# A change to a kernel

A Trainium2 kernel in raw Bass. Each change is traced through the code before it is run; then its result is given, and at the end why.

## The inputs

The reference program's inputs, by name, type and shape:

~~~text
x: float32 [2, 128, 2048]
ctx_4096: float32 [2, 2048, 2048]
L0_xattn_x1_scale: float32 [1]
L0_xattn_x1_zp: float32 [1]
L0_xattn_x2_scale: float32 [1]
L0_xattn_x2_zp: float32 [1]
L0_attn_weight: float32 [2048, 2048]
L0_attn_mask: int32 [2048, 2048]
L0_ffn_gate_t: int32 [7168, 2048]
L0_ffn_up_t: int32 [7168, 2048]
L0_ffn_down_t: int32 [2048, 7168]
L0_ffn_gate_s: float32 [7168]
L0_ffn_up_s: float32 [7168]
L0_ffn_down_s: float32 [2048]
~~~

## The kernel

This version passes the check below.

~~~python
from contextlib import ExitStack
import concourse.bass as bass
from concourse import mybir
P = 128
D = 2048
B = 2
KT = D // P
FF = 7168
FT = FF // P
BANK = 512
NB = D // BANK
BLK = 32
RAW = 8
CONV = 4
EPS = 1e-5
ROUND = 2.0 ** 23
QMAX = 255.0
XSCALE = 2.0 ** 10
ALU = mybir.AluOpType
ACT = mybir.ActivationFunctionType
F32 = mybir.dt.float32
F16 = mybir.dt.float16
I32 = mybir.dt.int32
U8 = mybir.dt.uint8
AXX = mybir.AxisListType.X
CTX_TILES = B * KT
ATT_TILES = 2 * KT
GU_TILES = 2 * FT
EARLY = 4
LATE = 3
CHUNKS = FT // 4
DOWN_TILES = NB * CHUNKS
def perceiver_layer(nc, x, ctx, x1_scale, x1_zp, x2_scale, x2_zp, w_t, mask_t, gate, up, down,
                    gate_s, up_s, down_s, out):
    with ExitStack() as es:
        def sb(name, shape, dt):
            return es.enter_context(nc.sbuf_tensor(name, shape, dt))
        def sem(name):
            return es.enter_context(nc.semaphore(name))
        raw = sb("raw", [P, RAW, D], F32)
        conv = sb("conv", [P, CONV, D], F16)
        X = sb("X", [P, B, D], F32)
        L = sb("L", [P, B, D], F32)
        xt16 = sb("xt16", [P, KT * 2 * B * P], F16)
        q1t = xt16[:, :].rearrange("p (b k s r) -> p b k s r", b=B, k=KT, s=2)
        xnt = xt16[:, :].rearrange("p (k s r) -> p k s r", k=KT, s=2)
        xt32 = sb("xt32", [P, KT, B * P], F32)
        hid = sb("hid", [P, FT, 2, B * P], F16)
        ident = sb("ident", [P, P], F32)
        gate_lo, up_lo, gate_sum, up_sum, silu, h32 = (xt32[:, 2 * n:2 * n + 2, :] for n in range(6))
        gs = sb("gs", [P, FT], F32)
        us = sb("us", [P, FT], F32)
        blk_sum = sb("blk_sum", [P, 2, D // BLK], F32)
        blk_sum_t = sb("blk_sum_t", [P, 2, D // BLK], F32)
        blk_tot = sb("blk_tot", [P, 2, 2], F32)
        blk_on_t = sb("blk_on_t", [P, 2, D // BLK], F32)
        blk_on = sb("blk_on", [P, 2, D // BLK], F32)
        stats = sb("stats", [P, B, NB * 6], F32)
        small = sb("small", [P, 48], F32)
        def col(n):
            return small[:, n:n + 1]
        s1, z1, s2, z2, r1, r2, zc2, dz2, s12, cdz, gmax, umax, gall, uall, fscale, finv, epsc, tmpc = map(col, range(18))
        mean_var = [small[:, 20 + 2 * b:22 + 2 * b] for b in range(B)]
        std = [col(24 + b) for b in range(B)]
        rstd = [col(26 + b) for b in range(B)]
        newt = [col(28 + b) for b in range(B)]
        rowsum = [col(30 + b) for b in range(B)]
        bank = [es.enter_context(nc.psum_tensor(f"bank{n}", [P, BANK], F32)) for n in range(8)]
        scalars_in = sem("scalars_in")
        x_in = [sem(f"x_in{b}") for b in range(B)]
        scales_in = sem("scales_in")
        down_s_in = sem("down_s_in")
        raw_in = [sem(f"raw_in{s}") for s in range(RAW)]
        out_done_early = sem("out_done_early")
        out_done_last = sem("out_done_last")
        ident_ready = sem("ident_ready")
        step = sem("step")
        const_ready = sem("const_ready")
        var_ready = sem("var_ready")
        std_ready = sem("std_ready")
        norm_ready = sem("norm_ready")
        q_affine = sem("q_affine")
        q_ready = sem("q_ready")
        transposed = sem("transposed")
        hi_ready = sem("hi_ready")
        lo_ready = sem("lo_ready")
        fp32_ready = sem("fp32_ready")
        ctx_quantised = sem("ctx_quantised")
        conv_ready = sem("conv_ready")
        early_ready = sem("early_ready")
        conv_used = sem("conv_used")
        sum_done = sem("sum_done")
        mask_read = sem("mask_read")
        mask_step = sem("mask_step")
        weight_ready = sem("weight_ready")
        weight_used = sem("weight_used")
        max_ready = sem("max_ready")
        max_all = sem("max_all")
        scale_ready = sem("scale_ready")
        gate_done = sem("gate_done")
        up_done = sem("up_done")
        gate_lo_ready = sem("gate_lo_ready")
        up_lo_ready = sem("up_lo_ready")
        gate_sum_ready = sem("gate_sum_ready")
        up_sum_ready = sem("up_sum_ready")
        silu_ready = sem("silu_ready")
        prod_ready = sem("prod_ready")
        high_ready = sem("high_ready")
        hidden_ready = sem("hidden_ready")
        down_ready = sem("down_ready")
        down_used = sem("down_used")
        down_row0 = sem("down_row0")
        scaled_sum = sem("scaled_sum")
        out_ready = sem("out_ready")
        down_scale = L[:, 0, :]
        q8 = hid[:, 0:12, :, :].rearrange("p f h r -> p (f h r)").bitcast(U8)
        ctx8 = [q8[:, s * D:(s + 1) * D] for s in range(CONV)]
        x8 = [q8[:, (CONV + b) * D:(CONV + b + 1) * D] for b in range(B)]
        def q1t_at(b, j, h):
            return (bank[4 + j][:, :].rearrange("p (m r) -> p m r", m=4), q1t[:, b, 4 * j:4 * j + 4, h, :])
        def xnt_at(b, j, h):
            return (bank[4 * b + j][:, :].rearrange("p (m r) -> p m r", m=4),
                    xnt[:, 4 * j:4 * j + 4, h, b * P:(b + 1) * P])
        block = es.enter_context(nc.Block())
        @block.sync
        def _(sp):
            for dst, src in ((s1, x1_scale), (z1, x1_zp), (s2, x2_scale), (z2, x2_zp)):
                sp.dma_start(dst, src.partition_broadcast(P)).then_inc(scalars_in, 16)
            for b in range(B):
                sp.dma_start(X[:, b, :], x[b]).then_inc(x_in[b], 16)
            sp.dma_start(gs[:, :], gate_s).then_inc(scales_in, 16)
            sp.dma_start(us[:, :], up_s).then_inc(scales_in, 16)
            def ctx_round(i, first):
                for s in range(RAW):
                    if not first:
                        sp.wait_ge(ctx_quantised, (i - 1) * RAW + s + 1)
                    sp.dma_start(raw[:, s, :], ctx[i * RAW + s]).then_inc(raw_in[s], 16)
            ctx_round(0, True)
            with sp.Fori(1, CTX_TILES // RAW) as i:
                ctx_round(i, False)
            def att_round(i, first):
                for s in range(RAW):
                    pair = i * (RAW // 2) + s // 2
                    if first:
                        sp.wait_ge(ctx_quantised, CTX_TILES - RAW + s + 1)
                    elif s % 2 == 0:
                        sp.wait_ge(mask_read, pair - RAW // 2 + 1)
                    else:
                        sp.wait_ge(weight_used, pair - RAW // 2 + 1)
                    if s % 2 == 0:
                        sp.dma_start(raw[:, s, :].bitcast(I32), mask_t[pair]).then_inc(raw_in[s], 16)
                    else:
                        sp.dma_start(raw[:, s, :], w_t[pair]).then_inc(raw_in[s], 16)
            att_round(0, True)
            with sp.Fori(1, ATT_TILES // RAW) as i:
                att_round(i, False)
            def gu_round(i, first):
                for s in range(RAW):
                    f = i * (RAW // 2) + s // 2
                    if not first:
                        sp.wait_ge(conv_ready, (i - 1) * RAW + (CTX_TILES - EARLY) + s + 1)
                    elif s % 2 == 0:
                        sp.wait_ge(mask_read, KT - RAW // 2 + s // 2 + 1)
                    else:
                        sp.wait_ge(weight_used, KT - RAW // 2 + s // 2 + 1)
                    src = gate[f] if s % 2 == 0 else up[f]
                    sp.dma_start(raw[:, s, :].bitcast(I32), src).then_inc(raw_in[s], 16)
            gu_round(0, True)
            for s in range(RAW):
                f = (RAW + s) // 2
                if s < EARLY:
                    sp.wait_ge(early_ready, s + 1)
                else:
                    sp.wait_ge(conv_ready, CTX_TILES - EARLY + s + 1)
                src = gate[f] if s % 2 == 0 else up[f]
                sp.dma_start(raw[:, s, :].bitcast(I32), src).then_inc(raw_in[s], 16)
            with sp.Fori(2, GU_TILES // RAW) as i:
                gu_round(i, False)
            def down_round(i, first):
                for s in range(RAW):
                    if first:
                        sp.wait_ge(conv_ready, CTX_TILES + GU_TILES - EARLY - RAW + s + 1)
                    else:
                        sp.wait_ge(down_ready, (i - 1) * RAW + s + 1)
                    sp.dma_start(raw[:, s, :].bitcast(I32), down[i * RAW + s]).then_inc(raw_in[s], 16)
            down_round(0, True)
            with sp.Fori(1, DOWN_TILES // RAW) as i:
                down_round(i, False)
            for b in range(B):
                sp.wait_ge(out_ready, (NB - 1) * B + b + 1)
                q = NB - 1
                sp.dma_start(out[b, :, q * BANK:(q + 1) * BANK],
                             X[:, b, q * BANK:(q + 1) * BANK]).then_inc(out_done_last, 16)
            sp.wait_ge(out_done_early, 16 * (NB - 1) * B)
            sp.wait_ge(out_done_last, 16 * B)
        @block.gpsimd
        def _(pool):
            nc.gpsimd.memset(ident[:, :], 0.0).then_inc(ident_ready, 1)
            pool.wait_ge(ident_ready, 1)
            nc.gpsimd.affine_select(out=ident[:, :], in_=ident[:, :], compare_op=ALU.not_equal, fill=1.0,
                                    base=0, pattern=[[-1, P]], channel_multiplier=1).then_inc(ident_ready, 1)
            pool.wait_ge(max_ready, 2)
            nc.gpsimd.partition_all_reduce(small[:, 12:14], small[:, 10:12], P,
                                           bass.bass_isa.ReduceOp.max).then_inc(max_all, 1)
            pool.wait_ge(transposed, 4 * 6)
            pool.dma_start(down_scale, down_s.partition_broadcast(P)).then_inc(down_s_in, 16)
            for q in range(NB - 1):
                for b in range(B):
                    pool.wait_ge(out_ready, q * B + b + 1)
                    pool.dma_start(out[b, :, q * BANK:(q + 1) * BANK],
                                   X[:, b, q * BANK:(q + 1) * BANK]).then_inc(out_done_early, 16)
        @block.tensor
        def _(pe):
            pe.wait_ge(ident_ready, 2)
            def transposes(b, lo_bank, n=None):
                for j in range(NB):
                    if n is not None:
                        pe.wait_ge(norm_ready, n * NB + j + 1)
                    for m in range(4):
                        k = 4 * j + m
                        last = nc.tensor.transpose(bank[lo_bank + j][:, m * P:(m + 1) * P],
                                                   L[:, b, k * P:(k + 1) * P], ident[:, :])
                    last.then_inc(transposed, 1)
            def stage1_bank(b, k, slot, j, start, stop):
                for h in range(2):
                    last = nc.tensor.matmul(bank[4 * b + j][:, :], q1t[:, b, k, h, :],
                                            conv[:, slot, j * BANK:(j + 1) * BANK],
                                            start=start and h == 0, stop=stop and h == 1)
                return last
            def stage1_tile(b, k, slot, start):
                for j in range(NB):
                    last = stage1_bank(b, k, slot, j, start, False)
                last.then_inc(conv_used, 1)
            def stage1(b, between):
                c = b * KT
                pe.wait_ge(conv_ready, c + 1)
                stage1_tile(b, 0, c % CONV, True)
                with pe.Fori(0, 2) as i:
                    for m in range(1, 1 + CONV):
                        pe.wait_ge(conv_ready, i * CONV + (c + m + 1))
                        stage1_tile(b, i * CONV + m, (c + m) % CONV, False)
                between()
                for k in range(1 + 2 * CONV, KT - LATE):
                    pe.wait_ge(conv_ready, c + k + 1)
                    stage1_tile(b, k, (c + k) % CONV, False)
                for j in range(NB):
                    for k in range(KT - LATE, KT):
                        if j == 0:
                            pe.wait_ge(conv_ready, c + k + 1)
                        last = stage1_bank(b, k, (c + k) % CONV, j, False, k == KT - 1)
                        if j == NB - 1:
                            last.then_inc(conv_used, 1)
                        elif k == KT - 1:
                            last.then_inc(sum_done, 1)
            def transpose_q1():
                pe.wait_ge(q_ready, 2)
                transposes(1, 4)
            pe.wait_ge(q_ready, 1)
            transposes(0, 4)
            pe.wait_ge(lo_ready, 4)
            stage1(0, transpose_q1)
            pe.wait_ge(lo_ready, 8)
            stage1(1, lambda: transposes(0, 0, 0))
            def stage2_bank(k, b, j):
                return nc.tensor.matmul(bank[4 * b + j][:, :], xt32[:, k, b * P:(b + 1) * P],
                                        raw[:, (2 * k + 1) % RAW, j * BANK:(j + 1) * BANK],
                                        start=k == 0, stop=k == KT - 1)
            pe.wait_ge(fp32_ready, 4)
            pe.wait_ge(weight_ready, 1)
            for j in range(NB):
                stage2_bank(0, 0, j)
            transposes(1, 4, 1)
            pe.wait_ge(fp32_ready, 8)
            for j in range(NB):
                last = stage2_bank(0, 1, j)
            last.then_inc(weight_used, 1)
            for k in range(1, KT - LATE):
                pe.wait_ge(weight_ready, k + 1)
                for b in range(B):
                    for j in range(NB):
                        last = stage2_bank(k, b, j)
                last.then_inc(weight_used, 1)
            for b in range(B):
                for j in range(NB):
                    for k in range(KT - LATE, KT):
                        if b == 0 and j == 0:
                            pe.wait_ge(weight_ready, k + 1)
                        last = stage2_bank(k, b, j)
                        if b == B - 1 and j == NB - 1:
                            last.then_inc(weight_used, 1)
                        elif k == KT - 1:
                            last.then_inc(sum_done, 1)
                    if b == 1 and j == 1:
                        transposes(0, 0, 2)
            def gate_up_part(j, g, rows):
                for k in range(KT):
                    last = nc.tensor.matmul(bank[2 * j + g][:, :].rearrange("p (h r) -> p h r", h=2)[:, :, rows],
                                            conv[:, (2 * j + g) % CONV, k * P:(k + 1) * P],
                                            xnt[:, k, :, rows],
                                            start=k == 0 and rows.start == 0, stop=k == KT - 1,
                                            skip_group_check=rows.stop - rows.start < B * P)
                return last
            def gate_up(f, j, free):
                for g, done in enumerate((gate_done, up_done)):
                    pe.wait_ge(conv_ready, 2 * f + (CTX_TILES - EARLY + g + 1))
                    if free:
                        pe.wait_ge(gate_sum_ready if g == 0 else up_sum_ready, f - 3)
                    gate_up_part(j, g, slice(0, B * P)).then_inc(done, 1)
            row0, row1 = slice(0, P), slice(P, 2 * P)
            pe.wait_ge(lo_ready, 12)
            for n in range(3):
                pe.wait_ge(early_ready, n + 1)
                gate_up_part(n // 2, n % 2, row0)
            transposes(1, 4, 3)
            pe.wait_ge(lo_ready, 16)
            for n in range(3):
                gate_up_part(n // 2, n % 2, row1).then_inc(gate_done if n % 2 == 0 else up_done, 1)
            pe.wait_ge(early_ready, 4)
            gate_up_part(1, 1, slice(0, B * P)).then_inc(up_done, 1)
            for j in range(2, 4):
                gate_up(j, j, False)
            with pe.Fori(1, FT // 4) as i:
                for j in range(4):
                    gate_up(i * 4 + j, j, True)
            def down_chunk(q, c, n, slot, start, stop):
                pe.wait_ge(down_ready, n + 1)
                for b in range(B):
                    for m in range(4):
                        for h in range(2):
                            last = nc.tensor.matmul(bank[2 * q + b][:, :],
                                                    hid[:, c * 4 + m, h, b * P:(b + 1) * P],
                                                    conv[:, slot, m * BANK:(m + 1) * BANK],
                                                    start=start and m == 0 and h == 0,
                                                    stop=stop and m == 3 and h == 1)
                    if stop and b == 0:
                        last.then_inc(down_row0, 1)
                last.then_inc(down_used, 1)
            pe.wait_ge(hidden_ready, FT - 3)
            for q in range(NB):
                n0 = q * CHUNKS
                down_chunk(q, 0, n0, n0 % CONV, True, False)
                with pe.Fori(0, (CHUNKS - 2) // CONV) as i:
                    for m in range(1, 1 + CONV):
                        down_chunk(q, i * CONV + m, i * CONV + (n0 + m), (n0 + m) % CONV, False, False)
                pe.wait_ge(hidden_ready, FT)
                down_chunk(q, CHUNKS - 1, n0 + CHUNKS - 1, (n0 + CHUNKS - 1) % CONV, False, True)
        @block.scalar
        def _(act):
            def root(n, b):
                act.wait_ge(var_ready, n + 1)
                nc.scalar.activation(std[b], newt[b], ACT.Sqrt).then_inc(std_ready, 1)
            def quantise_affine(b):
                act.wait_ge(q_affine, 2 * b + 1)
                nc.scalar.activation(x8[b], L[:, b, :], ACT.Identity, bias=z1, scale=r1).then_inc(q_affine, 1)
            def high_halves(n, at, b):
                for j in range(NB):
                    act.wait_ge(transposed, n + j + 1)
                    src, to = at(b, j, 0)
                    nc.scalar.activation(to, src, ACT.Copy).then_inc(hi_ready, 1)
            def context_round(i, first=False):
                for s in range(RAW):
                    act.wait_ge(raw_in[s], i * 16 + 16)
                    if not (first and s < CONV):
                        act.wait_ge(conv_ready, i * RAW + (s - CONV + 1))
                    nc.scalar.activation(ctx8[s % CONV], raw[:, s, :], ACT.Identity, bias=z2,
                                         scale=r2).then_inc(ctx_quantised, 1)
            act.wait_ge(const_ready, 1)
            root(0, 0)
            quantise_affine(0)
            high_halves(0, q1t_at, 0)
            context_round(0, True)
            root(1, 1)
            quantise_affine(1)
            context_round(1)
            high_halves(4, q1t_at, 1)
            context_round(2)
            root(2, 0)
            context_round(3)
            def fp32_copies(n, b):
                for j in range(NB):
                    act.wait_ge(transposed, n + j + 1)
                    nc.scalar.activation(xt32[:, 4 * j:4 * j + 4, b * P:(b + 1) * P],
                                         bank[4 * b + j][:, :].rearrange("p (m r) -> p m r", m=4),
                                         ACT.Copy).then_inc(fp32_ready, 1)
            fp32_copies(8, 0)
            root(3, 1)
            fp32_copies(12, 1)
            root(4, 0)
            def early_tile(n):
                act.wait_ge(raw_in[n], 16 * (1 + (CTX_TILES + ATT_TILES) // RAW))
                nc.scalar.activation(conv[:, n, :], raw[:, n, :].bitcast(I32), ACT.Copy).then_inc(early_ready, 1)
            early_tile(0)
            early_tile(1)
            high_halves(16, xnt_at, 0)
            early_tile(2)
            root(5, 1)
            high_halves(20, xnt_at, 1)
            early_tile(3)
            def hidden_act(f, j, free):
                scale = bass.ds(f, 1)
                act.wait_ge(gate_done, f + 1)
                if free:
                    act.wait_ge(gate_sum_ready, f - 1)
                    act.wait_ge(up_sum_ready, f - 1)
                nc.scalar.activation(gate_lo[:, j % 2, :], bank[2 * j][:, B * P:], ACT.Copy).then_inc(gate_lo_ready, 1)
                act.wait_ge(up_done, f + 1)
                nc.scalar.activation(up_lo[:, j % 2, :], bank[2 * j + 1][:, B * P:], ACT.Copy,
                                     scale=us[:, scale]).then_inc(up_lo_ready, 1)
                act.wait_ge(gate_sum_ready, f + 1)
                if free:
                    act.wait_ge(prod_ready, f - 1)
                nc.scalar.activation(silu[:, j % 2, :], gate_sum[:, j % 2, :], ACT.Silu,
                                     scale=gs[:, scale]).then_inc(silu_ready, 1)
            act.wait_ge(scale_ready, 1)
            for j in range(4):
                hidden_act(j, j, j >= 2)
            with act.Fori(1, FT // 4) as i:
                for j in range(4):
                    hidden_act(i * 4 + j, j, True)
            def down_round(i, first):
                for s in range(RAW):
                    act.wait_ge(raw_in[s], i * 16 + 16 * (1 + (CTX_TILES + ATT_TILES + GU_TILES) // RAW))
                    if first and s < CONV:
                        act.wait_ge(gate_done if s % 2 == 0 else up_done, FT - 1 + s // 2)
                    else:
                        act.wait_ge(down_used, i * RAW + (s - CONV + 1))
                    nc.scalar.activation(conv[:, s % CONV, :], raw[:, s, :].bitcast(I32),
                                         ACT.Copy).then_inc(down_ready, 1)
            down_round(0, True)
            with act.Fori(1, DOWN_TILES // RAW) as i:
                down_round(i, False)
        @block.vector
        def _(dve):
            count = [0]
            def then(ins):
                count[0] += 1
                ins.then_inc(step, 1)
                dve.wait_ge(step, count[0])
            vec = nc.vector
            dve.wait_ge(scalars_in, 64)
            vec.reciprocal(r1, s1)
            vec.reciprocal(r2, s2)
            vec.tensor_tensor(s12, s1, s2, ALU.mult)
            then(vec.tensor_scalar(zc2, z2, 0.0, QMAX, ALU.max, ALU.min))
            then(vec.tensor_scalar(zc2, zc2, ROUND, None, ALU.add))
            then(vec.tensor_scalar(zc2, zc2, ROUND, None, ALU.subtract))
            then(vec.tensor_tensor(dz2, z2, zc2, ALU.subtract))
            then(vec.tensor_tensor(cdz, s12, dz2, ALU.mult))
            vec.tensor_copy(tmpc, s12).then_inc(const_ready, 1)
            def stats_of(b, j):
                return vec.bn_stats(stats[:, b, 6 * j:6 * j + 6], X[:, b, j * BANK:(j + 1) * BANK])
            def variance(b):
                then(vec.bn_aggr(mean_var[b], stats[:, b, :]))
                vec.tensor_scalar(newt[b], mean_var[b][:, 1:2], EPS, None, ALU.add).then_inc(var_ready, 1)
            def inverse_root(n, b, scale):
                dve.wait_ge(std_ready, n + 1)
                then(vec.reciprocal(rstd[b], std[b]))
                then(vec.tensor_tensor(std[b], rstd[b], rstd[b], ALU.mult))
                then(vec.tensor_tensor(std[b], std[b], newt[b], ALU.mult))
                then(vec.tensor_scalar(std[b], std[b], -0.5 * scale, 1.5 * scale, ALU.mult, ALU.add))
                then(vec.tensor_tensor(rstd[b], rstd[b], std[b], ALU.mult))
            def normalised(b, cols):
                return vec.tensor_scalar(L[:, b, cols], X[:, b, cols], mean_var[b][:, 0:1], rstd[b],
                                         ALU.subtract, ALU.mult)
            def normalise(n, b, scale):
                inverse_root(n, b, scale)
                for j in range(NB):
                    normalised(b, slice(j * BANK, (j + 1) * BANK)).then_inc(norm_ready, 1)
            def low_halves(n, at, b):
                for j in range(NB):
                    dve.wait_ge(hi_ready, n + j + 1)
                    src, to = at(b, j, 1)
                    high = at(b, j, 0)[1]
                    vec.tensor_tensor(to, src, high, ALU.subtract).then_inc(lo_ready, 1)
            def quantise_x(b):
                dve.wait_ge(x_in[b], 16)
                for j in range(NB):
                    last = stats_of(b, j)
                then(last)
                variance(b)
                inverse_root(b, b, 1.0)
                normalised(b, slice(0, D)).then_inc(q_affine, 1)
                dve.wait_ge(q_affine, 2 * b + 2)
                vec.tensor_scalar(L[:, b, :], x8[b], z1, None, ALU.subtract).then_inc(q_ready, 1)
                dve.wait_ge(q_ready, b + 1)
                then(vec.reduce_sum(rowsum[b], L[:, b, :], AXX))
                then(vec.tensor_tensor(rowsum[b], rowsum[b], cdz, ALU.mult))
                then(vec.tensor_scalar(X[:, b, :], X[:, b, :], rowsum[b], None, ALU.subtract))
            def context_round(i, first, slots=range(RAW)):
                for s in slots:
                    dve.wait_ge(ctx_quantised, i * RAW + (s + 1))
                    if not (first and s < CONV):
                        dve.wait_ge(conv_used, i * RAW + (s - CONV + 1))
                    vec.tensor_scalar(conv[:, s % CONV, :], ctx8[s % CONV], zc2, None,
                                      ALU.subtract).then_inc(conv_ready, 1)
            def residual(n, b, scale, last_done):
                cols = [slice(j * BANK, (j + 1) * BANK) for j in range(NB)]
                added = []
                for j in range(NB + 1):
                    if j < NB:
                        dve.wait_ge(*((sum_done, n + j) if j < NB - 1 or not last_done else last_done))
                        vec.scalar_tensor_tensor(X[:, b, cols[j]], bank[4 * b + j][:, :], scale, X[:, b, cols[j]],
                                                 ALU.mult, ALU.add).then_inc(step, 1)
                        count[0] += 1
                        added.append(count[0])
                    if j > 0:
                        dve.wait_ge(step, added[j - 1])
                        last = stats_of(b, j - 1)
                then(last)
                variance(b)
            quantise_x(0)
            low_halves(0, q1t_at, 0)
            context_round(0, True)
            quantise_x(1)
            context_round(1, False)
            low_halves(4, q1t_at, 1)
            context_round(2, False, range(0, 4))
            residual(1, 0, s12, (conv_used, KT))
            context_round(2, False, range(4, RAW))
            normalise(2, 0, 1.0)
            context_round(3, False)
            def att_pair(k, s):
                u = (s // 2) % 2
                dve.wait_ge(raw_in[s], k[1])
                vec.tensor_reduce(blk_sum[:, u, :],
                                  raw[:, s, :].bitcast(I32).rearrange("p (n c) -> p n c", c=BLK),
                                  AXX, ALU.add).then_inc(mask_read, 1)
                dve.wait_ge(mask_read, k[0] + 1)
                vec.transpose(blk_sum_t[:, u, :], blk_sum[:, u, :]).then_inc(mask_step, 1)
                dve.wait_ge(mask_step, k[0] * 4 + 1)
                vec.tensor_reduce(blk_tot[:, u, :], blk_sum_t[:, u, :].rearrange("p (n c) -> p n c", c=BLK),
                                  AXX, ALU.add).then_inc(mask_step, 1)
                dve.wait_ge(mask_step, k[0] * 4 + 2)
                vec.tensor_scalar(blk_on_t[:, u, :].rearrange("p (n c) -> p n c", c=BLK),
                                  blk_tot[:, u, :].unsqueeze(2).to_broadcast([P, 2, BLK]), 0.0, None,
                                  ALU.is_gt).then_inc(mask_step, 1)
                dve.wait_ge(mask_step, k[0] * 4 + 3)
                vec.transpose(blk_on[:, u, :], blk_on_t[:, u, :]).then_inc(mask_step, 1)
                dve.wait_ge(mask_step, k[0] * 4 + 4)
                dve.wait_ge(raw_in[s + 1], k[1])
                w = raw[:, s + 1, :].rearrange("p (n c) -> p n c", c=BLK)
                vec.tensor_tensor(w, w, blk_on[:, u, :].unsqueeze(2).to_broadcast([P, D // BLK, BLK]),
                                  ALU.mult).then_inc(weight_ready, 1)
            att_pair((0, 16 * (1 + CTX_TILES // RAW)), 0)
            residual(4, 1, s12, (conv_used, 2 * KT))
            normalise(3, 1, 1.0)
            for k in range(1, RAW // 2):
                att_pair((k, 16 * (1 + CTX_TILES // RAW)), 2 * k)
            with dve.Fori(1, ATT_TILES // RAW) as i:
                for s in range(0, RAW, 2):
                    att_pair((i * (RAW // 2) + s // 2, i * 16 + 16 * (1 + CTX_TILES // RAW)), s)
            dve.wait_ge(scales_in, 32)
            vec.tensor_reduce(gmax, gs[:, :], AXX, ALU.max, apply_absolute_value=True).then_inc(max_ready, 1)
            vec.tensor_reduce(umax, us[:, :], AXX, ALU.max, apply_absolute_value=True).then_inc(max_ready, 1)
            dve.wait_ge(max_all, 1)
            then(vec.tensor_scalar(fscale, gall, uall, float(D) ** 2, ALU.mult, ALU.mult))
            then(vec.tensor_scalar(fscale, fscale, 1e-30, 1e30, ALU.max, ALU.min))
            then(vec.tensor_scalar(fscale.bitcast(I32), fscale.bitcast(I32), 0x7F800000, None, ALU.bitwise_and))
            then(vec.tensor_scalar(finv, fscale, 2.0 ** -14, None, ALU.mult))
            then(vec.reciprocal(fscale, finv))
            then(vec.tensor_scalar(gs[:, :], gs[:, :], 1.0 / XSCALE, None, ALU.mult))
            vec.tensor_scalar(us[:, :], us[:, :], fscale, 1.0 / XSCALE, ALU.mult, ALU.mult).then_inc(scale_ready, 1)
            def gate_up_tile(f, i, j, g, free):
                s = 2 * j + g
                dve.wait_ge(raw_in[s], i * 16 + 16 * (1 + (CTX_TILES + ATT_TILES) // RAW))
                if free:
                    dve.wait_ge(gate_done if g == 0 else up_done, f - 1)
                vec.tensor_copy(conv[:, s % CONV, :], raw[:, s, :].bitcast(I32)).then_inc(conv_ready, 1)
            def hidden_tile(f, j):
                dve.wait_ge(gate_lo_ready, f + 1)
                vec.tensor_tensor(gate_sum[:, j % 2, :], bank[2 * j][:, 0:B * P], gate_lo[:, j % 2, :],
                                  ALU.add).then_inc(gate_sum_ready, 1)
                dve.wait_ge(up_lo_ready, f + 1)
                vec.scalar_tensor_tensor(up_sum[:, j % 2, :], bank[2 * j + 1][:, 0:B * P], us[:, bass.ds(f, 1)],
                                         up_lo[:, j % 2, :], ALU.mult, ALU.add).then_inc(up_sum_ready, 1)
                dve.wait_ge(up_sum_ready, f + 1)
                dve.wait_ge(silu_ready, f + 1)
                vec.tensor_tensor(h32[:, j % 2, :], up_sum[:, j % 2, :], silu[:, j % 2, :],
                                  ALU.mult).then_inc(prod_ready, 1)
                dve.wait_ge(prod_ready, f + 1)
                high, low = (hid[:, bass.ds(f, 1), h, :].rearrange("p a r -> p (a r)") for h in range(2))
                vec.tensor_copy(high, h32[:, j % 2, :]).then_inc(high_ready, 1)
                dve.wait_ge(high_ready, f + 1)
                vec.tensor_tensor(low, h32[:, j % 2, :], high, ALU.subtract).then_inc(hidden_ready, 1)
            residual(7, 0, 1.0, None)
            normalise(4, 0, XSCALE)
            low_halves(8, xnt_at, 0)
            residual(11, 1, 1.0, (weight_used, KT))
            normalise(5, 1, XSCALE)
            low_halves(12, xnt_at, 1)
            for j in range(2, 4):
                for g in range(2):
                    gate_up_tile(j, 0, j, g, True)
                hidden_tile(j - 2, j - 2)
            with dve.Fori(1, FT // 4) as i:
                for j in range(4):
                    for g in range(2):
                        gate_up_tile(i * 4 + j, i, j, g, True)
                    hidden_tile(i * 4 + (j - 2), (j - 2) % 4)
            for f in range(FT - 2, FT):
                hidden_tile(f, f % 4)
            dve.wait_ge(down_s_in, 16)
            then(vec.tensor_scalar(down_scale, down_scale, finv, None, ALU.mult))
            for q in range(NB):
                cols = slice(q * BANK, (q + 1) * BANK)
                for b in range(B):
                    if b == 0:
                        dve.wait_ge(down_row0, q + 1)
                    else:
                        dve.wait_ge(down_used, (q + 1) * CHUNKS)
                    part = L[:, 1, b * BANK:(b + 1) * BANK]
                    then(vec.tensor_tensor(part, bank[2 * q + b][:, :], down_scale[:, cols], ALU.mult))
                    vec.tensor_tensor(X[:, b, cols], X[:, b, cols], part, ALU.add).then_inc(out_ready, 1)
def kernel(x, ctx_4096, L0_xattn_x1_scale, L0_xattn_x1_zp, L0_xattn_x2_scale, L0_xattn_x2_zp,
           L0_attn_weight, L0_attn_mask, L0_ffn_gate_t, L0_ffn_up_t, L0_ffn_down_t,
           L0_ffn_gate_s, L0_ffn_up_s, L0_ffn_down_s):
    import numpy as np
    import concourse.bacc as bacc
    from concourse import mybir as mb
    from concourse.bass_utils import run_bass_kernel_spmd
    def tiles_of_up(w):
        w = np.asarray(w).reshape(FT, P, KT, P).transpose(0, 3, 2, 1)
        return np.ascontiguousarray(w).reshape(FT, P, D)
    down = np.asarray(L0_ffn_down_t).T.reshape(CHUNKS, 4, P, NB, BANK).transpose(3, 0, 2, 1, 4)
    data = {
        "x": np.asarray(x),
        "ctx": np.asarray(ctx_4096).reshape(CTX_TILES, P, D),
        "x1_scale": np.asarray(L0_xattn_x1_scale), "x1_zp": np.asarray(L0_xattn_x1_zp),
        "x2_scale": np.asarray(L0_xattn_x2_scale), "x2_zp": np.asarray(L0_xattn_x2_zp),
        "w_t": np.ascontiguousarray(np.asarray(L0_attn_weight).T).reshape(KT, P, D),
        "mask_t": np.ascontiguousarray(np.asarray(L0_attn_mask).T).reshape(KT, P, D),
        "gate": tiles_of_up(L0_ffn_gate_t),
        "up": tiles_of_up(L0_ffn_up_t),
        "down": np.ascontiguousarray(down).reshape(DOWN_TILES, P, D),
        "gate_s": np.ascontiguousarray(np.asarray(L0_ffn_gate_s).reshape(FT, P).T),
        "up_s": np.ascontiguousarray(np.asarray(L0_ffn_up_s).reshape(FT, P).T),
        "down_s": np.asarray(L0_ffn_down_s),
    }
    nc = bacc.Bacc("TRN2", target_bir_lowering=False, num_devices=1)
    args = [nc.dram_tensor(f"in_{name}", a.shape, mb.dt.from_np(a.dtype), kind="ExternalInput").ap()
            for name, a in data.items()]
    out = nc.dram_tensor("out", (B, P, D), mb.dt.float32, kind="ExternalOutput").ap()
    perceiver_layer(nc, *args, out)
    result = run_bass_kernel_spmd(nc, [{f"in_{name}": a for name, a in data.items()}], core_ids=[0])
    return result.results[0]["out"]
~~~

## The check

Each version is built for the chip and then run in the instruction-level simulator with its race detector on. The run must end, and the outputs must be finite and agree with the reference within bounds. A version can fail by a data race, a semaphore race, a deadlock, NaN or inf, wrong values, a read of memory that it has not written, or a refusal by the build. The simulator fills memory that was never written with NaN and refuses most reads of bytes that still belong to an earlier tile. The race detector takes semaphore waits and drains, with what follows from them, as order. Queue order serves between TensorE's matmuls and transposes, except in the row-tile case below; on another engine it does not order a compute instruction's write after an earlier compute instruction's read, whatever the distance. It also counts as data races, when nothing orders them, two engines on one PSUM bank and 32-partition quadrant, reads included; two matmuls from different row tiles of one tiling mode into one bank and quadrant; and two Pool instructions in which different Q7 cores both read or both write the same 16 partitions, the cores being counted from each operand's start partition. A wait on an engine's compute instruction covers its earlier compute instructions. Most reads of SBUF or PSUM bytes last written under another tensor's name are refused, padding included.

## Change 1, to the kernel above

~~~diff
--- before.py
+++ after.py
@@ -10,6 +10,7 @@
 BANK = 512
 NB = D // BANK
 BLK = 32
+NBLK = D // BLK
 RAW = 8
 CONV = 4
 EPS = 1e-5
@@ -19,6 +20,7 @@
 ALU = mybir.AluOpType
 ACT = mybir.ActivationFunctionType
 F32 = mybir.dt.float32
+F32R = mybir.dt.float32r
 F16 = mybir.dt.float16
 I32 = mybir.dt.int32
 U8 = mybir.dt.uint8
@@ -45,16 +47,25 @@
         q1t = xt16[:, :].rearrange("p (b k s r) -> p b k s r", b=B, k=KT, s=2)
         xnt = xt16[:, :].rearrange("p (k s r) -> p k s r", k=KT, s=2)
         xt32 = sb("xt32", [P, KT, B * P], F32)
+        with ExitStack() as scope:
+            def early(name, shape, dt):
+                return scope.enter_context(nc.sbuf_tensor(name, shape, dt))
+            ctx8 = [early(f"ctx8_{s}", [P, D], U8)[:, :] for s in range(CONV)]
+            x8 = [early(f"x8_{b}", [P, D], U8)[:, :] for b in range(B)]
+            w_hi = early("w_hi", [P, D], F32R)
+            w_lo = early("w_lo", [P, D], F32R)
+            xt_hi = early("xt_hi", [P, KT // 2, B * P], F32R)
+            xt_lo = early("xt_lo", [P, KT // 2, B * P], F32R)
         hid = sb("hid", [P, FT, 2, B * P], F16)
         ident = sb("ident", [P, P], F32)
         gate_lo, up_lo, gate_sum, up_sum, silu, h32 = (xt32[:, 2 * n:2 * n + 2, :] for n in range(6))
         gs = sb("gs", [P, FT], F32)
         us = sb("us", [P, FT], F32)
-        blk_sum = sb("blk_sum", [P, 2, D // BLK], F32)
-        blk_sum_t = sb("blk_sum_t", [P, 2, D // BLK], F32)
-        blk_tot = sb("blk_tot", [P, 2, 2], F32)
-        blk_on_t = sb("blk_on_t", [P, 2, D // BLK], F32)
-        blk_on = sb("blk_on", [P, 2, D // BLK], F32)
+        blk_sum = sb("blk_sum", [P, 2 * NBLK], F32)
+        blk_sum_t = sb("blk_sum_t", [P, 2 * NBLK], F32)
+        blk_tot = sb("blk_tot", [P, 4], F32)
+        blk_on_t = sb("blk_on_t", [P, 2 * NBLK], F32)
+        blk_on = sb("blk_on", [P, 2 * NBLK], F32)
         stats = sb("stats", [P, B, NB * 6], F32)
         small = sb("small", [P, 48], F32)
         def col(n):
@@ -93,7 +104,12 @@
         mask_read = sem("mask_read")
         mask_step = sem("mask_step")
         weight_ready = sem("weight_ready")
+        even_masked = sem("even_masked")
+        w_hi_ready = sem("w_hi_ready")
+        group_ready = sem("group_ready")
         weight_used = sem("weight_used")
+        x_hi_ready = sem("x_hi_ready")
+        x_lo_ready = sem("x_lo_ready")
         max_ready = sem("max_ready")
         max_all = sem("max_all")
         scale_ready = sem("scale_ready")
@@ -113,9 +129,8 @@
         scaled_sum = sem("scaled_sum")
         out_ready = sem("out_ready")
         down_scale = L[:, 0, :]
-        q8 = hid[:, 0:12, :, :].rearrange("p f h r -> p (f h r)").bitcast(U8)
-        ctx8 = [q8[:, s * D:(s + 1) * D] for s in range(CONV)]
-        x8 = [q8[:, (CONV + b) * D:(CONV + b + 1) * D] for b in range(B)]
+        def even_tiles(b, j):
+            return bank[4 * b + j][:, :].rearrange("p (m two r) -> p m two r", two=2, r=P)[:, :, 0, :]
         def q1t_at(b, j, h):
             return (bank[4 + j][:, :].rearrange("p (m r) -> p m r", m=4), q1t[:, b, 4 * j:4 * j + 4, h, :])
         def xnt_at(b, j, h):
@@ -138,31 +153,39 @@
             ctx_round(0, True)
             with sp.Fori(1, CTX_TILES // RAW) as i:
                 ctx_round(i, False)
-            def att_round(i, first):
-                for s in range(RAW):
-                    pair = i * (RAW // 2) + s // 2
-                    if first:
-                        sp.wait_ge(ctx_quantised, CTX_TILES - RAW + s + 1)
-                    elif s % 2 == 0:
-                        sp.wait_ge(mask_read, pair - RAW // 2 + 1)
-                    else:
-                        sp.wait_ge(weight_used, pair - RAW // 2 + 1)
-                    if s % 2 == 0:
-                        sp.dma_start(raw[:, s, :].bitcast(I32), mask_t[pair]).then_inc(raw_in[s], 16)
-                    else:
-                        sp.dma_start(raw[:, s, :], w_t[pair]).then_inc(raw_in[s], 16)
-            att_round(0, True)
-            with sp.Fori(1, ATT_TILES // RAW) as i:
-                att_round(i, False)
+            def load_mask(k, s):
+                sp.dma_start(raw[:, s, :].bitcast(I32), mask_t[k]).then_inc(raw_in[s], 16)
+            def load_weights(k, s):
+                sp.dma_start(raw[:, s, :], w_t[k]).then_inc(raw_in[s], 16)
+            for s, (load, k) in enumerate([(load_mask, 0), (load_weights, 0), (load_mask, 1), (load_weights, 1),
+                                           (load_mask, 2), (load_mask, 3), (load_weights, 2), (load_weights, 3)]):
+                sp.wait_ge(ctx_quantised, CTX_TILES - RAW + s + 1)
+                load(k, s)
+            def load_group(g, s, first):
+                sp.wait_ge(mask_read, 2 * g - 3)
+                load_mask(2 * g, s)
+                sp.wait_ge(*((weight_used, 1) if first else (mask_read, 2 * g - 2)))
+                load_mask(2 * g + 1, s + 1)
+                sp.wait_ge(*((mask_read, 2) if first else (group_ready, g - 2)))
+                load_weights(2 * g, s + 2)
+                sp.wait_ge(weight_used, 2 * g - 2)
+                load_weights(2 * g + 1, s + 3)
+            load_group(2, 0, True)
+            load_group(3, 4, False)
+            with sp.Fori(2, ATT_TILES // RAW) as i:
+                load_group(i * 2, 0, False)
+                load_group(i * 2 + 1, 4, False)
             def gu_round(i, first):
                 for s in range(RAW):
                     f = i * (RAW // 2) + s // 2
                     if not first:
                         sp.wait_ge(conv_ready, (i - 1) * RAW + (CTX_TILES - EARLY) + s + 1)
-                    elif s % 2 == 0:
-                        sp.wait_ge(mask_read, KT - RAW // 2 + s // 2 + 1)
+                    elif s % 4 < 2:
+                        sp.wait_ge(mask_read, KT - 4 + 2 * (s // 4) + s % 4 + 1)
+                    elif s % 4 == 2:
+                        sp.wait_ge(group_ready, KT // 2 - 2 + s // 4)
                     else:
-                        sp.wait_ge(weight_used, KT - RAW // 2 + s // 2 + 1)
+                        sp.wait_ge(weight_used, KT - 4 + 2 * (s // 4) + 2)
                     src = gate[f] if s % 2 == 0 else up[f]
                     sp.dma_start(raw[:, s, :].bitcast(I32), src).then_inc(raw_in[s], 16)
             gu_round(0, True)
@@ -262,9 +285,13 @@
             pe.wait_ge(lo_ready, 8)
             stage1(1, lambda: transposes(0, 0, 0))
             def stage2_bank(k, b, j):
-                return nc.tensor.matmul(bank[4 * b + j][:, :], xt32[:, k, b * P:(b + 1) * P],
-                                        raw[:, (2 * k + 1) % RAW, j * BANK:(j + 1) * BANK],
-                                        start=k == 0, stop=k == KT - 1)
+                out, rows, cols = bank[4 * b + j][:, :], slice(b * P, (b + 1) * P), slice(j * BANK, (j + 1) * BANK)
+                if k % 2 == 0 and k > 0:
+                    nc.tensor.matmul(out, xt_hi[:, k // 2, rows], w_hi[:, cols], start=False, stop=False)
+                    nc.tensor.matmul(out, xt_lo[:, k // 2, rows], w_hi[:, cols], start=False, stop=False)
+                    return nc.tensor.matmul(out, xt_hi[:, k // 2, rows], w_lo[:, cols], start=False, stop=False)
+                slot = 2 * k + 1 if k < 2 else 4 * (k // 2 % 2) + 3
+                return nc.tensor.matmul(out, xt32[:, k, rows], raw[:, slot, cols], start=k == 0, stop=k == KT - 1)
             pe.wait_ge(fp32_ready, 4)
             pe.wait_ge(weight_ready, 1)
             for j in range(NB):
@@ -274,17 +301,20 @@
             for j in range(NB):
                 last = stage2_bank(0, 1, j)
             last.then_inc(weight_used, 1)
+            pe.wait_ge(weight_ready, 2)
             for k in range(1, KT - LATE):
-                pe.wait_ge(weight_ready, k + 1)
+                if k == 2:
+                    pe.wait_ge(x_lo_ready, 8)
+                if k % 2 == 0:
+                    pe.wait_ge(group_ready, k // 2)
                 for b in range(B):
                     for j in range(NB):
                         last = stage2_bank(k, b, j)
                 last.then_inc(weight_used, 1)
+            pe.wait_ge(group_ready, KT // 2 - 1)
             for b in range(B):
                 for j in range(NB):
                     for k in range(KT - LATE, KT):
-                        if b == 0 and j == 0:
-                            pe.wait_ge(weight_ready, k + 1)
                         last = stage2_bank(k, b, j)
                         if b == B - 1 and j == NB - 1:
                             last.then_inc(weight_used, 1)
@@ -382,9 +412,20 @@
                     nc.scalar.activation(xt32[:, 4 * j:4 * j + 4, b * P:(b + 1) * P],
                                          bank[4 * b + j][:, :].rearrange("p (m r) -> p m r", m=4),
                                          ACT.Copy).then_inc(fp32_ready, 1)
+                    nc.scalar.activation(xt_hi[:, 2 * j:2 * j + 2, b * P:(b + 1) * P], even_tiles(b, j),
+                                         ACT.Copy).then_inc(x_hi_ready, 1)
             fp32_copies(8, 0)
             root(3, 1)
             fp32_copies(12, 1)
+            def weights_high(g, s, first):
+                act.wait_ge(even_masked, g)
+                if not first:
+                    act.wait_ge(weight_used, 2 * g - 1)
+                nc.scalar.activation(w_hi[:, :], raw[:, s, :], ACT.Copy).then_inc(w_hi_ready, 1)
+            weights_high(1, 6, True)
+            with act.Fori(1, KT // 4) as i:
+                weights_high(i * 2, 2, False)
+                weights_high(i * 2 + 1, 6, False)
             root(4, 0)
             def early_tile(n):
                 act.wait_ge(raw_in[n], 16 * (1 + (CTX_TILES + ATT_TILES) // RAW))
@@ -414,21 +455,27 @@
             act.wait_ge(scale_ready, 1)
             for j in range(4):
                 hidden_act(j, j, j >= 2)
-            with act.Fori(1, FT // 4) as i:
+            with act.Fori(1, FT // 4 - 1) as i:
                 for j in range(4):
                     hidden_act(i * 4 + j, j, True)
-            def down_round(i, first):
+            for j in range(3):
+                hidden_act(FT - 4 + j, j, True)
+            def down_tile(i, s, first):
+                act.wait_ge(raw_in[s], i * 16 + 16 * (1 + (CTX_TILES + ATT_TILES + GU_TILES) // RAW))
+                if first and s < CONV:
+                    act.wait_ge(gate_done if s % 2 == 0 else up_done, FT - 1 + s // 2)
+                else:
+                    act.wait_ge(down_used, i * RAW + (s - CONV + 1))
+                nc.scalar.activation(conv[:, s % CONV, :], raw[:, s, :].bitcast(I32),
+                                     ACT.Copy).then_inc(down_ready, 1)
+            down_tile(0, 0, True)
+            down_tile(0, 1, True)
+            hidden_act(FT - 1, 3, True)
+            for s in range(2, RAW):
+                down_tile(0, s, True)
+            with act.Fori(1, DOWN_TILES // RAW) as i:
                 for s in range(RAW):
-                    act.wait_ge(raw_in[s], i * 16 + 16 * (1 + (CTX_TILES + ATT_TILES + GU_TILES) // RAW))
-                    if first and s < CONV:
-                        act.wait_ge(gate_done if s % 2 == 0 else up_done, FT - 1 + s // 2)
-                    else:
-                        act.wait_ge(down_used, i * RAW + (s - CONV + 1))
-                    nc.scalar.activation(conv[:, s % CONV, :], raw[:, s, :].bitcast(I32),
-                                         ACT.Copy).then_inc(down_ready, 1)
-            down_round(0, True)
-            with act.Fori(1, DOWN_TILES // RAW) as i:
-                down_round(i, False)
+                    down_tile(i, s, False)
         @block.vector
         def _(dve):
             count = [0]
@@ -519,36 +566,62 @@
             context_round(2, False, range(4, RAW))
             normalise(2, 0, 1.0)
             context_round(3, False)
-            def att_pair(k, s):
-                u = (s // 2) % 2
-                dve.wait_ge(raw_in[s], k[1])
-                vec.tensor_reduce(blk_sum[:, u, :],
+            def sum_mask(k, m, s, landed):
+                dve.wait_ge(raw_in[s], landed)
+                vec.tensor_reduce(blk_sum[:, m * NBLK:(m + 1) * NBLK],
                                   raw[:, s, :].bitcast(I32).rearrange("p (n c) -> p n c", c=BLK),
                                   AXX, ALU.add).then_inc(mask_read, 1)
-                dve.wait_ge(mask_read, k[0] + 1)
-                vec.transpose(blk_sum_t[:, u, :], blk_sum[:, u, :]).then_inc(mask_step, 1)
-                dve.wait_ge(mask_step, k[0] * 4 + 1)
-                vec.tensor_reduce(blk_tot[:, u, :], blk_sum_t[:, u, :].rearrange("p (n c) -> p n c", c=BLK),
+                dve.wait_ge(mask_read, k + 1)
+            def blocks_on(n, g):
+                w = n * NBLK
+                vec.transpose(blk_sum_t[:, 0:w], blk_sum[:, 0:w]).then_inc(mask_step, 1)
+                dve.wait_ge(mask_step, g * 4 + 1)
+                vec.tensor_reduce(blk_tot[:, 0:w // BLK], blk_sum_t[:, 0:w].rearrange("p (n c) -> p n c", c=BLK),
                                   AXX, ALU.add).then_inc(mask_step, 1)
-                dve.wait_ge(mask_step, k[0] * 4 + 2)
-                vec.tensor_scalar(blk_on_t[:, u, :].rearrange("p (n c) -> p n c", c=BLK),
-                                  blk_tot[:, u, :].unsqueeze(2).to_broadcast([P, 2, BLK]), 0.0, None,
+                dve.wait_ge(mask_step, g * 4 + 2)
+                vec.tensor_scalar(blk_on_t[:, 0:w].rearrange("p (n c) -> p n c", c=BLK),
+                                  blk_tot[:, 0:w // BLK].unsqueeze(2).to_broadcast([P, w // BLK, BLK]), 0.0, None,
                                   ALU.is_gt).then_inc(mask_step, 1)
-                dve.wait_ge(mask_step, k[0] * 4 + 3)
-                vec.transpose(blk_on[:, u, :], blk_on_t[:, u, :]).then_inc(mask_step, 1)
-                dve.wait_ge(mask_step, k[0] * 4 + 4)
-                dve.wait_ge(raw_in[s + 1], k[1])
-                w = raw[:, s + 1, :].rearrange("p (n c) -> p n c", c=BLK)
-                vec.tensor_tensor(w, w, blk_on[:, u, :].unsqueeze(2).to_broadcast([P, D // BLK, BLK]),
-                                  ALU.mult).then_inc(weight_ready, 1)
-            att_pair((0, 16 * (1 + CTX_TILES // RAW)), 0)
+                dve.wait_ge(mask_step, g * 4 + 3)
+                vec.transpose(blk_on[:, 0:w], blk_on_t[:, 0:w]).then_inc(mask_step, 1)
+                dve.wait_ge(mask_step, g * 4 + 4)
+            def mask_weights(m, s, landed):
+                dve.wait_ge(raw_in[s], landed)
+                w = raw[:, s, :].rearrange("p (n c) -> p n c", c=BLK)
+                on = blk_on[:, m * NBLK:(m + 1) * NBLK].unsqueeze(2).to_broadcast([P, NBLK, BLK])
+                return vec.tensor_tensor(w, w, on, ALU.mult)
+            def att_single(k, landed):
+                sum_mask(k, 0, 2 * k, landed)
+                blocks_on(1, k)
+                mask_weights(0, 2 * k + 1, landed).then_inc(weight_ready, 1)
+            def att_group(g, s, landed, first):
+                for m in range(2):
+                    sum_mask(g * 2 + m, m, s + m, landed)
+                blocks_on(2, g + 1)
+                mask_weights(0, s + 2, landed).then_inc(even_masked, 1)
+                mask_weights(1, s + 3, landed)
+                dve.wait_ge(w_hi_ready, g)
+                if not first:
+                    dve.wait_ge(weight_used, g * 2 - 1)
+                vec.tensor_tensor(w_lo[:, :], raw[:, s + 2, :], w_hi[:, :].bitcast(F32),
+                                  ALU.subtract).then_inc(group_ready, 1)
+            def x_low(b):
+                for j in range(NB):
+                    dve.wait_ge(x_hi_ready, b * NB + j + 1)
+                    at = (slice(None), slice(2 * j, 2 * j + 2), slice(b * P, (b + 1) * P))
+                    vec.tensor_tensor(xt_lo[at], even_tiles(b, j), xt_hi[at].bitcast(F32),
+                                      ALU.subtract).then_inc(x_lo_ready, 1)
+            landed = 16 * (1 + CTX_TILES // RAW)
+            att_single(0, landed)
+            x_low(0)
             residual(4, 1, s12, (conv_used, 2 * KT))
             normalise(3, 1, 1.0)
-            for k in range(1, RAW // 2):
-                att_pair((k, 16 * (1 + CTX_TILES // RAW)), 2 * k)
+            att_single(1, landed)
+            x_low(1)
+            att_group(1, 4, landed, True)
             with dve.Fori(1, ATT_TILES // RAW) as i:
-                for s in range(0, RAW, 2):
-                    att_pair((i * (RAW // 2) + s // 2, i * 16 + 16 * (1 + CTX_TILES // RAW)), s)
+                att_group(i * 2, 0, i * 16 + landed, False)
+                att_group(i * 2 + 1, 4, i * 16 + landed, False)
             dve.wait_ge(scales_in, 32)
             vec.tensor_reduce(gmax, gs[:, :], AXX, ALU.max, apply_absolute_value=True).then_inc(max_ready, 1)
             vec.tensor_reduce(umax, us[:, :], AXX, ALU.max, apply_absolute_value=True).then_inc(max_ready, 1)
~~~

### Trace

1. The diff in order.
- Constants NBLK=64 and F32R.
- ctx8, x8, w_hi, w_lo, xt_hi and xt_lo in an inner stack that closes before `hid`; blk_* become flat.
- New semaphores even_masked, w_hi_ready, group_ready, x_hi_ready, x_lo_ready; view even_tiles over bank[4b+j]; q8 removed.
- SP: attention loads in groups of two masks and two weights; gu_round's first waits.
- PE: stage2_bank uses three F32R matmuls for even k>0; stage-2 waits.
- ACT: xt_hi copies in fp32_copies, weights_high, the last hidden_act placed after two down tiles.
- DVE: att_single, att_group, x_low.

2. Space. The scope holds 4*2048 + 2*2048 + 4*8192 = 45056 bytes, under the 57344 of `hid` that replaces it, so the peak stays with `hid`. In bytes: raw 65536; conv, X, L, xt16, xt32 81920; hid 57344; ident 512; gs and us 448; blk_* 2064; stats and small 384. The sum is 208208, against about 208 KiB. It fits.

3. Can the reuse of those bytes by `hid` collide with old readers? DVE first writes hid in hidden_tile(0,0), after `residual(11, 1, 1.0, (weight_used, KT))`. PE's reads of w_hi, w_lo, xt_hi and xt_lo have finished by then, and the ACT writes precede the group_ready that PE waited for. DVE's ctx8 reads precede conv_ready, which PE waited for before conv_used. Hid is read by PE only where hid was written. Closed.

4. SP slots. Initial loads: slots 0..7 = M0, W0, M1, W1, M2, M3, W2, W3. Group 2 into 0..3 waits mask_read 1, weight_used 1, mask_read 2, weight_used 2, which are the readers of M0, W0, M1, W1. Group 3 into 4..7 waits mask_read 3, 4, group_ready 1, weight_used 4, the readers of M2, M3, W2, W3. Group 4 waits 5, 6, group_ready 2, weight_used 6. Group 7 waits 11, 12, group_ready 5, weight_used 12. The ACT read of W2 is also covered, because DVE waits w_hi_ready before group_ready. Each slot gets four loads, so raw_in reaches 80, 96, 112, 128, matching `i * 16 + landed` with landed=80.

5. gu_round(0). Slots 0,1 wait mask_read 13,14; slots 4,5 wait 15,16; slots 2,6 wait group_ready 6,7; slots 3,7 wait weight_used 14,16. Those tiles are M12, M13, M14, M15, W12, W14, W13, W15. Correct.

6. PE operands. Odd k: k=1 slot 3, k=3 slot 7, k=5 slot 3, k=13 slot 3, k=15 slot 7; these match s+3. group_ready g comes after the odd weight's masking, and a wait covers earlier instructions of the engine. w_hi for g waits weight_used 2g-1, so k=2g-2 is done; for g=7 that is 13, and k=12 gives the thirteenth increment. w_lo has the same wait. No slip there.

7. Mask arithmetic. For two masks w=128 and blk_tot has four columns; tile m owns columns 2m and 2m+1. Vector transposes work per 32x32 block, so tile m's flags return to columns 64m..64m+63. mask_step uses index 0, 1 for singles and g+1 = 2..8 for groups, with four increments each. Consistent.

8. even_tiles: bank[4b+j] split as (m two r) picks transposes k=4j and 4j+2, stored at xt_hi[2j] and [2j+1], i.e. k//2. The index is right. DVE's x_low has one PSUM input and one SBUF input, which the PSUM page of the Trainium skill allows.

9. Who may overwrite those banks before they are read? These banks are then the stage-2 accumulators. ACT in fp32_copies issues the Copy with `.then_inc(fp32_ready, 1)` and then a second read of the same bank with `.then_inc(x_hi_ready, 1)`. DVE reads it a third time in x_low, with `.then_inc(x_lo_ready, 1)`. PE does:
`pe.wait_ge(fp32_ready, 4)`, `pe.wait_ge(weight_ready, 1)`, `stage2_bank(0, 0, j)`.
k=0 has start=True and writes bank[0..3].

10. First half by values. fp32_ready reaches 4 when ACT's fp32 copy of bank 3 completes; the xt_hi copy of bank 3 comes after it, so it is not covered. weight_ready reaches 1 at the end of att_single(0), and x_low(0) is issued after that on DVE. PE may therefore write bank 0 with the k=0 product while DVE still reads transposed values from it. Does some other wait help? The only PE wait on x_lo_ready is `if k == 2: pe.wait_ge(x_lo_ready, 8)`, after k=0 and k=1; PE has no wait on x_hi_ready at all.

11. Second half. PE runs transposes(1,4,1), which wait norm_ready 5..8 from `normalise(3, 1, 1.0)`. DVE reaches normalise only after x_low(0) on its queue, but that comes after PE's writes to banks 0..3 and does not help them. Then `pe.wait_ge(fp32_ready, 8)` and `stage2_bank(0, 1, j)` write banks 4..7. DVE issues att_single(1) in full, with its chain of waited steps, before x_low(1). PE's wait on weight_ready 2 follows its k=0 writes, so x_low(1) would very likely even read product sums instead of transposes, giving bad xt_lo. ACT's xt_hi read of bank 7 is likewise open.

12. Do DVE and ACT meet on a bank? x_low j waits x_hi_ready b*4+j+1, and ACT has then left bank 4b+j. That pair is closed.

13. Deadlock question. weights_high(1) needs even_masked 1, after x_low(1), which needs x_hi_ready 8, issued earlier on ACT. PE's x_lo_ready 8 depends on neither group. root(4,0) comes after weights_high(7), while DVE's residual(7,0) comes after att_group(7). No cycle shows.

14. Down tail. down_tile(0,0) waits gate_done 55 and down_tile(0,1) waits up_done 55; neither needs hidden_act(55). PE's f=55 sum waits need gate_sum_ready and up_sum_ready 52. Progress holds.

15. Weighing. Loads, slots and group semaphores hold. The unordered accesses include PE's k=0 writes to banks 0..7 against the new ACT and DVE reads, with no wait on any schedule. Wrong xt_lo values would follow, but the race detector should meet the bank access first. The forecast is a data race on PSUM.

Verdict before the run: it fails with a data race (chance of passing: 3 in 100).

### Result

The version failed with a data race.

~~~text
PsumBankConflict: PSUM bank conflict (core 0): PE WRITE(bank0) and the earlier DVE READ(bank0) both use PSUM bank 0, partitions 0-31, and nothing orders them: the earlier instruction is DVE instruction #107 and engine PE is only synchronized with DVE instructions through #106.
Prior Instruction I-4427 : DVE TensorTensor wait:S[x_hi_ready]>=1 out=[dt.float32r@xt_lo_set:[[2048, 128], [256, 2], [1, 128]]] in=[dt.float32@bank0_set:[[512, 128], [256, 2], [1, 128]], dt.float32@xt_hi_set:[[2048, 128], [256, 2], [1, 128]]] op=AluOpType.subtract  update:S[x_lo_ready]++1
Current Instruction I-914 :  PE Matmult wait:S[weight_ready]>=1 out=[dt.float32@bank0_set:[[512, 128], [1, 512]]] in=[dt.float32@raw_set+2048:[[16384, 128], [1, 512]], dt.float32@xt32_set:[[4096, 128], [1, 128]]] start_tensor_calc=True stop_tensor_calc=False tile_size=(128, 128) tile_position=(0, 0) 
~~~

## Trying a fix

Steps 9 to 11 found this. DVE #107 is bank 0's subtract in x_low(0), waiting x_hi_ready>=1; PE's wait weight_ready>=1 covers DVE only through #106. PE needs x_lo_ready 4 before banks 0-3 and 8 before banks 4-7; these also cover ACT's reads.

~~~diff
--- before.py
+++ after.py
@@ -294,4 +294,5 @@
                 return nc.tensor.matmul(out, xt32[:, k, rows], raw[:, slot, cols], start=k == 0, stop=k == KT - 1)
             pe.wait_ge(fp32_ready, 4)
+            pe.wait_ge(x_lo_ready, 4)
             pe.wait_ge(weight_ready, 1)
             for j in range(NB):
@@ -299,4 +300,5 @@
             transposes(1, 4, 1)
             pe.wait_ge(fp32_ready, 8)
+            pe.wait_ge(x_lo_ready, 8)
             for j in range(NB):
                 last = stage2_bank(0, 1, j)
~~~

Each x_low subtract follows the matching xt_hi copy, so counts 4 and 8 put both new readers before the k=0 writes. No cycle appears: x_low(0) needs only ACT's copies, and x_low(1) needs transposes(1, 4, 1), which PE issues before waiting for 8, plus att_single(1), whose tiles are loaded initially. Space is unchanged. The remaining risk is a hidden fault in the F32R products, their accuracy, or the later group handshakes. Chance of passing: 85 in 100.

The patched version passed the check.

The pass confirms that `x_lo_ready` 4 and 8 cure the fault; the patched version was not run on a chip. The second wait, for banks 4 to 7, was not tested alone. The PE gives up starting its `b = 1` products for `k = 0` before `x_low(1)` ends. The `fp32_ready` waits and the wait at `k == 2` are now redundant. The forecast's "needs only ACT's copies" leaves out `att_single(0, landed)`, which precedes `x_low(0)` on the DVE queue.

## Why change 1 failed

The deciding rule is the check's bank rule, in line with the PSUM page of the Trainium skill: two engines on one bank and quadrant need order, reads included. Before the change, the ACT copy carrying `fp32_ready` was the transposed bank's only reader.

A chip is exposed: that page gives PSUM_COLLISION, status 1004, and mostly wrong data for readers that overlap.

The trace in hindsight. The trace's forecast was right. Steps 9 and 10 decided it.

Step 15 is too wide: "PE's k=0 writes to banks 0..7 against the new ACT and DVE reads, with no wait on any schedule". For ACT, banks 3 and 7 alone are open: `fp32_ready` 4 covers the second copies of banks 0 to 2, and 8 those of banks 4 to 6. DVE's reads are open on all eight. Steps 10 and 11 had banks 3 and 7 right.

The failing run settles the DVE pair on bank 0. The ACT pairs and the late `x_low(1)` of step 11 were not run to a report; the patched version orders them all.

To carry over. When a change adds readers to a PSUM bank that another engine will reuse, check that the writer's wait before its first new write covers the last reader on every engine. A wait placed at a later use of the result does not protect the bank.
